# A change to a kernel

A Trainium2 kernel in raw Bass. Each change is traced through the code before it is run; then its result is given, and at the end why.

## The inputs

From the reference program:

~~~python
kernel_name = 'mk_flamingo_gated_d2_seqx_r8_73eee4'
~~~

The reference program's inputs, by name, type and shape:

~~~text
x: float32 [4, 256, 512]
ctx_4096: float32 [4, 64, 512]
mask_1x1xSxS2_ff0: float32 [1, 1, 256, 64]
g_xattn: float32 [2]
g_ffn: float32 [2]
L0_xattn_Wq: float32 [512, 4096]
L0_xattn_Wk: float32 [512, 512]
L0_xattn_Wv: float32 [512, 512]
L0_xattn_Wo: float32 [4096, 512]
L0_ffn_Wg: float32 [1376, 512]
L0_ffn_Wu: float32 [1376, 512]
L0_ffn_Wd: float32 [512, 1376]
L0_ffn_ag: float32 [1376]
L0_ffn_au: float32 [1376]
L0_ffn_ad: float32 [512]
L1_xattn_q_proj_w: float32 [4096, 512]
L1_xattn_k_proj_w: float32 [1024, 512]
L1_xattn_v_proj_w: float32 [1024, 512]
L1_xattn_o_proj_w: float32 [512, 4096]
L1_xattn_q_norm_w: float32 [128]
L1_xattn_k_norm_w: float32 [128]
L1_ffn_W_gate: float16 [1792, 512]
L1_ffn_W_up: float16 [1792, 512]
L1_ffn_W_down: float16 [512, 1792]
~~~

## The kernel

This version passes the check below. Parts that the changes do not touch are left out, as marked.

~~~python
from contextlib import ExitStack
import concourse.bass as bass
from concourse import mybir
F32 = mybir.dt.float32
F32R = mybir.dt.float32r
F16 = mybir.dt.float16
ALU = mybir.AluOpType
ACT = mybir.ActivationFunctionType
AX_X = mybir.AxisListType.X
P = 128
BATCH, SEQ, DM = 4, 256, 512
CTX = 64
HD = 128
HEADS = 32
KV0, KV1 = 4, 8
KC = DM // P
NT = BATCH * SEQ // P
TB = SEQ // P
KVL0 = SEQ + CTX
# ... lines 20 to 30 left out
NF0, NF1 = F0_PAD // P, F1 // P
def flamingo_two_layers(nc, x, ctxT, mask, g_xattn, g_ffn, wq0, wk0, wv0, wo0, wg0T, wu0T, wd0T,
                        ag, au, ad, wq1T, wk1T, wv1T, wo1T, qnorm, knorm, wg1T, wu1T, wd1T, out):
    ctx = ExitStack()
    def sem(name):
        return ctx.enter_context(nc.semaphore(name))
    def sb(stack, name, shape, dt=F32):
        return stack.enter_context(nc.sbuf_tensor(name, shape, dt))
    def f32(ap):
        return ap.bitcast(F32)
    with ctx:
        x_sb = sb(ctx, "x_sb", [P, NT, DM])
        xT_hi = sb(ctx, "xT_hi", [P, KC, NT * P], F32R)
        xT_lo = sb(ctx, "xT_lo", [P, KC, NT * P], F32R)
# ... lines 45 to 49 left out
        ln_out = sb(ctx, "ln_out", [P, 4, DM])
# ... lines 51 to 67 left out
        ad_row = sb(ctx, "ad_row", [P, DM])
        tgad = sb(ctx, "tgad", [P, DM])
# ... lines 70 to 72 left out
        wo_hi = sb(r0, "wo_hi", [P, 2, 2, DM], F32R)
        wo_lo = sb(r0, "wo_lo", [P, 2, 2, DM], F32R)
# ... lines 75 to 81 left out
        qT_hi = sb(r0, "qT_hi", [P, 4, 2 * SEQ], F32R)
        qT_lo = sb(r0, "qT_lo", [P, 4, 2 * SEQ], F32R)
        prob = sb(r0, "prob", [P, 2, 4, NCH0 * P])
        pT_hi = sb(r0, "pT_hi", [P, NCH0, 2 * SEQ], F32R)
        pT_lo = sb(r0, "pT_lo", [P, 2, 2 * SEQ], F32R)
        oT_hi = sb(r0, "oT_hi", [P, 2 * SEQ], F32R)
        oT_lo = sb(r0, "oT_lo", [P, 2 * SEQ], F32R)
# ... lines 89 to 93 left out
        def ffn_buffers(n, parts, behind=0):
# ... lines 95 to 98 left out
            for part in parts:
                t["gu_" + part] = sb(r, f"gu{n}_{part}", [P, 2, 2, KC, P], F32R)
            t["wd_hi"] = sb(r, f"wd{n}_hi", [P, 2, DM], F32R)
            if n == 0:
                sb(r, "wo_hi_odd_pairs", [P, 2, DM])
            t["s"] = sb(r, f"silu{n}", [P, 2, 2 * SEQ])
            if n == 0:
                sb(r, "wo_lo_odd_pairs", [P, 2, DM])
                t["wd_lo"] = sb(r, f"wd{n}_lo", [P, 2, DM], F32R)
# ... lines 108 to 115 stand in the diff
        ffn_t = [ffn_buffers(0, ("hi", "lo")), ffn_buffers(1, ("hi",), behind=2 * VW + K1 + 3 * Q1 + 4 * L1)]
        r1 = ExitStack()
        vw_hi = sb(r1, "vw_hi", [P, 2, 2, 2, DM], F32R)
        vw_lo = sb(r1, "vw_lo", [P, 2, 2, 2, DM], F32R)
        kq = sb(r1, "kq", [P, K1 + 2 * Q1], F32R)
        k1 = kq[:, 0:K1].rearrange("p (g b r n) -> p g b r n", g=2, b=BATCH, r=2)
        q1T_hi = kq[:, K1:K1 + Q1].rearrange("p (h n) -> p h n", h=GH1)
        q1T_2hi = kq[:, K1 + Q1:K1 + 2 * Q1].rearrange("p (h n) -> p h n", h=GH1)
        q1T_lo = sb(r1, "q1T_lo", [P, GH1, SEQ], F32R)
# ... lines 125 to 129 left out
        wo1_hi = sb(r1, "wo1_hi", [P, GH1, DM], F32R)
        wo1_lo = sb(r1, "wo1_lo", [P, GH1, DM], F32R)
# ... lines 132 to 139 left out
        p1T_hi = sb(r1, "p1T_hi", [P, 2, SEQ], F32R)
        p1T_lo = sb(r1, "p1T_lo", [P, 2, SEQ], F32R)
# ... lines 142 to 151 left out
        def bank(name):
            return ctx.enter_context(nc.psum_tensor(name, [P, 512], F32))
        bank_ss = ctx.enter_context(nc.psum_tensor("bank_s", [P, 3, 512], F32))
        bank_s = [bank_ss[:, 0, :], bank_ss[:, 1, :]]
# ... lines 156 to 159 left out
        ffn_g = [(bank_s[0], bank_s[1]), (bank_a, bank_s[0])]
        ffn_u = [(bank_o, bank_a), (bank_b, bank_s[1])]
        ffn_acc = [(*bank_t, bank_b), (*bank_t, bank_o)]
# ... lines 163 to 182 left out
        a_q, a_qhi, a_qlo = sem("a_q"), sem("a_q_hi"), sem("a_q_lo")
        a_s, a_max, a_exp = sem("a_scores"), sem("a_max"), sem("a_exp")
        a_rec, a_gain, a_dup = sem("a_recip"), sem("a_gain"), sem("a_dup")
        a_t, a_thi, a_tlo = sem("a_pT"), sem("a_pT_hi"), sem("a_pT_lo")
        a_pv, a_ohi, a_olo = sem("a_pv"), sem("a_o_hi"), sem("a_o_lo")
        a_wo, a_acc = sem("a_wo"), sem("a_acc")
        a_k, a_khi, a_klo = sem("a_k"), sem("a_k_hi"), sem("a_k_lo")
        a_vT, a_vTc = sem("a_vT"), sem("a_vT_copied")
        a_v, a_vhi, a_vlo = sem("a_v"), sem("a_v_hi"), sem("a_v_lo")
# ... lines 192 to 197 stand in the diff
        b_q, b_qhi, b_qlo, b_q2 = sem("b_q"), sem("b_q_hi"), sem("b_q_lo"), sem("b_q_twice_hi")
        b_ss, b_var, b_rms = sem("b_q_ss"), sem("b_q_var"), sem("b_q_rms")
        b_s, b_cross, b_add, b_log, b_mask = sem("b_scores"), sem("b_q_k_lo"), sem("b_added"), sem("b_logit"), sem("b_masked")
        b_max, b_sub, b_exp = sem("b_max"), sem("b_sub"), sem("b_exp")
        b_sum, b_rec, b_norm = sem("b_sum"), sem("b_recip"), sem("b_norm")
        b_t, b_thi, b_tlo = sem("b_pT"), sem("b_pT_hi"), sem("b_pT_lo")
        b_w, b_whi, b_wlo = sem("b_vw"), sem("b_vw_hi"), sem("b_vw_lo")
        b_o, b_acc = sem("b_out"), sem("b_acc")
        b_kr, b_krs, b_kss = sem("b_krow"), sem("b_krow_copied_and_squared"), sem("b_k_ss")
# ... lines 207 to 220 left out
        def ffn_order(nf):
            yield from (("gu", 0), ("gu", 1), ("wd", 0), ("gu", 2), ("wd", 1))
            for m in range(2 * nf):
                if m + 3 < 2 * nf:
                    yield "gu", m + 3
                if m + 2 < 2 * nf:
                    yield "wd", m + 2
        def add_ffn(n, wg, wu, wd):
            nf, at = NFS[n], {}
            part = "lo" if n == 0 else "hi"
            for what, m in ffn_order(nf):
                f, k = m % nf, len(stream)
                v = slot(k) if n == 0 else slot16(k)
                at[what, m] = k
# ... lines 235 to 237 left out
                else:
                    dmas = [(v[:, 0:DM], wd[f * P:(f + 1) * P, :])]
                stream.append((dmas, F[n][f"{what}_{part}"], m + 1))
            return at
        NFS = (NF0, NF1)
# ... lines 243 to 261 left out
        for n, (dmas, _, _) in enumerate(stream):
# ... lines 263 to 267 left out
        def load_kv(sp, n):
            if 1 <= n <= KV0:
                sp.wait_ge(a_wkv_lo, n)
            elif n > KV0:
# ... lines 272 to 276 left out
        def _(sp):
            x_rows = x.rearrange("(t p) d -> t p d", p=P)
            def load_x(t):
                sp.dma_start(x_sb[:, t, :], x_rows[t]).then_inc(s_x[t], 16)
# ... lines 281 to 293 left out
            for dst, src in ((gates[:, 0:2], g_xattn.rearrange("(a n) -> a n", a=1).broadcast_to([P, 2])),
# ... lines 295 to 297 left out
                             (ad_row[:, :], ad.rearrange("(a n) -> a n", a=1).broadcast_to([P, DM]))):
# ... lines 299 to 314 left out
            for t in range(NT):
                sp.wait_ge(F[1]["x"], t + 1)
                sp.dma_start(o_rows[t], x_sb[:, t, :]).then_inc(s_out, 16)
            sp.wait_ge(s_out, 16 * NT)
        def ve_ln_sums(ve, t, x_ready):
            x_ready(t)
            ve.bn_stats(ln_stats[:, t, :], x_sb[:, t, :]).then_inc(l_stats, 1)
        def ve_ln_stats(ve, k, b, x_ready):
            for t in (2 * b, 2 * b + 1):
                ve_ln_sums(ve, t, x_ready)
            ve_ln_var(ve, k, b)
# ... lines 326 to 332 left out
        def po_ln(po, k, b):
            po.wait_ge(l_var, BATCH * k + b + 1)
            po.tensor_tensor(ln_rstd[:, 2 * b:2 * b + 2], ln_var[:, 2 * b:2 * b + 2], neg_half[:, 0:2],
                             ALU.pow).then_inc(l_rstd, 1)
        def ve_ln_moments(ve, b):
            for t in (2 * b, 2 * b + 1):
                ve_ln_sums(ve, t, lambda t: x_after[0](ve, t))
# ... lines 340 to 347 left out
        def po_ln_bias(po, k, b, nmean_done):
            po.wait_ge(l_var, BATCH * k + b + 1)
            po.tensor_tensor(ln_bias[:, 2 * b:2 * b + 2], ln_mv[:, 2 * b:2 * b + 2, 0], neg_one[:, 0:2],
                             ALU.mult).then_inc(l_nmean, 1)
            po_ln(po, k, b)
            po.wait_ge(l_nmean, nmean_done)
            po.wait_ge(l_rstd, BATCH * k + b + 1)
            po.tensor_tensor(ln_bias[:, 2 * b:2 * b + 2], ln_bias[:, 2 * b:2 * b + 2], ln_rstd[:, 2 * b:2 * b + 2],
                             ALU.mult).then_inc(l_bias, 1)
        def ac_ln_norm_tile(ac, k, t, bias_done):
# ... lines 358 to 362 left out
            ac.activation(ln_out[:, t % 4, :], x_sb[:, t, :], ACT.Identity, bias=ln_bias[:, t:t + 1],
# ... lines 364 to 367 left out
        def ve_ln_norm(ve, k, b):
            ve.wait_ge(l_rstd, BATCH * k + b + 1)
            if BATCH * k + b >= 2:
                ve.wait_ge(l_tr, NT * k + 2 * b - 2)
            for t in (2 * b, 2 * b + 1):
                ve.tensor_scalar(ln_out[:, t % 4, :], x_sb[:, t, :], ln_mv[:, t, 0:1], ln_rstd[:, t:t + 1],
                                 ALU.subtract, ALU.mult).then_inc(l_xn, 1)
        def pe_ln_tile(pe, k, t, bank):
            pe.wait_ge(l_xn, NT * k + t + 1)
            for c in range(KC):
                mm = pe.transpose(bank[:, c * P:(c + 1) * P], ln_out[:, t % 4, c * P:(c + 1) * P], ident[:, :])
            mm.then_inc(l_tr, 1)
        def pe_ln(pe, k, b, banks):
            for t in (2 * b, 2 * b + 1):
                pe_ln_tile(pe, k, t, banks[t % 2])
        def ac_ln_tile(ac, k, t, bank):
            ac.wait_ge(l_tr, NT * k + t + 1)
            ac.activation(xT_hi[:, :, t * P:(t + 1) * P], bank[:, :].rearrange("p (c n) -> p c n", c=KC),
                          ACT.Copy).then_inc(l_hi, 1)
        def ac_ln(ac, k, b, banks):
            for t in (2 * b, 2 * b + 1):
                ac_ln_tile(ac, k, t, banks[t % 2])
        def ve_ln_lo(ve, k, b, banks):
            for t in (2 * b, 2 * b + 1):
                ve.wait_ge(l_hi, NT * k + t + 1)
                ve.tensor_tensor(xT_lo[:, :, t * P:(t + 1) * P], banks[t % 2][:, :].rearrange("p (c n) -> p c n", c=KC),
                                 f32(xT_hi[:, :, t * P:(t + 1) * P]), ALU.subtract).then_inc(l_lo, 1)
# ... lines 395 to 398 left out
        x_after = (lambda eng, t: eng.wait_ge(s_x[t], 16),
                   lambda eng, t: eng.wait_ge(a_acc, 4 * (KV0 * UNITS0 - BATCH + t // TB) + TB + t % TB + 1 + 2),
                   lambda eng, t: eng.wait_ge(F[0]["x"], t + 1),
                   lambda eng, t: eng.wait_ge(b_acc, 1 + 2 * BATCH * KV1 - NT + t + 1))
        def project(pe, out_ap, lhs, rhs, chunks=range(KC), first=True, last=True):
            (l_h, l_l), (r_h, r_l) = lhs, rhs
            for c in chunks:
                passes = [(l_h, r_h), (l_h, r_l)] + ([(l_l, r_h)] if l_l else [])
                for n, (a, b) in enumerate(passes):
                    mm = pe.matmul(out_ap, a(c), b(c), start=first and c == chunks[0] and n == 0,
                                   stop=last and c == chunks[-1] and n == len(passes) - 1)
            return mm
# ... lines 411 to 413 left out
        def pe_q(pe, g, blk, part, bank=bank_a, evacuated=0):
            par, slot_, hh, half = (blk // 4) % 2, blk % 4, blk % 2, blk % 4 // 2
# ... lines 416 to 420 left out
            mm = project(pe, bank[:, :],
                         (lambda c: wq_hi[:, par, c, hh * HD:(hh + 1) * HD], lambda c: wq_lo[:, par, c, hh * HD:(hh + 1) * HD]),
                         (lambda c: xT_hi[:, c, half * 512:(half + 1) * 512], lambda c: xT_lo[:, c, half * 512:(half + 1) * 512]),
                         chunks=Q_PARTS[part], first=part == 0, last=part == 1)
            if part == 1:
                mm.then_inc(a_q, 1)
        def pe_scores(pe, g, i, j):
# ... lines 428 to 438 left out
            q0 = (b % 2) * SEQ + c * P
            for n, (q, kk) in enumerate(((qT_hi, k_hi), (qT_hi, k_lo), (qT_lo, k_hi))):
                mm = pe.matmul(bank_s[j % 2][:, 0:KVL0], q[:, s, q0:q0 + P], kk[:, b, :], start=n == 0, stop=n == 2)
            mm.then_inc(a_s, 1)
# ... lines 443 to 452 left out
        def pe_pT(pe, g, i, step, last):
# ... lines 454 to 456 left out
            if step == 1 and i - 1 in VT_JOBS and not last:
                pe.wait_ge(a_vTc, per_g(3, g) + 3 + VT_JOBS.index(i - 1) + 1)
            if i - 1 in K_JOBS and not last and step > 0 and pT_bank[step] is job_bank_of(i - 1):
                pe.wait_ge(a_klo, per_g(3, g) + 3 + K_JOBS.index(i - 1) + 1)
            if i - 1 in V_JOBS and not last and step > 0 and pT_bank[step] is v_bank_of(i - 1):
                pe.wait_ge(a_vlo, per_g(BATCH, g) + BATCH + V_JOBS.index(i - 1) + 1)
# ... lines 463 to 466 left out
            for j in range(4):
                mm = pe.transpose(pT_bank_of(i, step, last)[:, j * P:(j + 1) * P], pT_chunk(i, j, c), ident[:, :])
            mm.then_inc(a_t, 1)
        def pe_pv(pe, g, i, last):
            b, done, bank = i % 4, per_g(3 * UNITS0, g) + 3 * i, pv_bank_of(i, last)
            pe.wait_ge(a_olo, per_g(UNITS0, g) + i + 1)
            pe.wait_ge(a_tlo, done + 1)
            pe.matmul(bank[:, :], v_hi[:, b, 2], pT_hi[:, 2], start=True, stop=False)
            pe.matmul(bank[:, :], v_lo[:, b, 2], pT_hi[:, 2], start=False, stop=False)
            for c in range(2):
                pe.wait_ge(a_thi, done + c + 2)
                pe.matmul(bank[:, :], v_hi[:, b, c], pT_hi[:, c], start=False, stop=False)
                pe.matmul(bank[:, :], v_lo[:, b, c], pT_hi[:, c], start=False, stop=False)
                pe.wait_ge(a_tlo, done + c + 2)
                mm = pe.matmul(bank[:, :], v_hi[:, b, c], pT_lo[:, c], start=False, stop=c == 1)
            mm.then_inc(a_pv, 1)
        def pe_wo(pe, g, i, hh):
            par = (i // 4) % 2
# ... lines 485 to 488 left out
            for c in range(TB):
                pe.wait_ge(a_acc, per_g(4 * UNITS0, g) + 4 * i + 2 * hh + c + 1)
                q0 = hh * SEQ + c * P
                for n, (o, w) in enumerate(((oT_hi, wo_hi), (oT_hi, wo_lo), (oT_lo, wo_hi))):
                    mm = pe.matmul(wo_bank[c][:, :], o[:, q0:q0 + P], w[:, par, hh, :], start=n == 0, stop=n == 2)
                mm.then_inc(a_wo, 1)
        def kv_rhs(n):
            if n < 2:
                return (lambda c: xT_hi[:, c, n * 512:(n + 1) * 512], lambda c: xT_lo[:, c, n * 512:(n + 1) * 512])
# ... lines 498 to 500 left out
        VT_JOBS, K_JOBS, V_JOBS = (8, 9, 10), (12, 13, 14), (12, 13, 14, 15)
# ... lines 502 to 504 left out
        def job_bank_of(i):
            return bank_t[1] if i == K_CTX_UNIT else bank_t[0]
        def v_bank_of(i):
            return bank_t[0] if i == K_CTX_UNIT else bank_t[1]
        def pe_k(pe, bank, n):
            project(pe, bank[:, :] if n < 2 else bank[:, 0:BATCH * CTX],
                    (lambda c: wkv_hi[:, 0, c, :], lambda c: wkv_lo[:, 0, c, :]), kv_rhs(n)).then_inc(a_k, 1)
        def pe_vT(pe, bank, n):
            project(pe, bank[:, :] if n < 2 else bank[:, 0:BATCH * CTX],
                    (lambda c: wkv_hi[:, 1, c, :], lambda c: wkv_lo[:, 1, c, :]), kv_rhs(n)).then_inc(a_vT, 1)
        def pe_v(pe, bank, b):
            for q in range(NCH0):
                mm = pe.transpose(bank[:, q * P:(q + 1) * P], vT[:, b, q, :], ident[:, :])
            mm.then_inc(a_v, 1)
        def pe_jobs0(pe, g, i):
            if i == VT_JOBS[0]:
                pe.wait_ge(a_wkv_lo, g + 2)
            if i in VT_JOBS:
                pe_vT(pe, job_bank, KV_ORDER[VT_JOBS.index(i)])
            if i in K_JOBS and i != K_CTX_UNIT:
                pe_k(pe, job_bank, K_LOOP[K_JOBS.index(i)])
            if i in V_JOBS:
                if i == V_JOBS[0]:
                    pe.wait_ge(a_vTc, per_g(3, g) + 6)
                pe_v(pe, v_bank_of(i), V_JOBS.index(i))
        def pe_unit0(pe, g, i, last):
# ... lines 531 to 544 left out
            if i == K_CTX_UNIT and not last:
                pe_k(pe, job_bank_of(i), 2)
# ... lines 547 to 570 left out
        def pe_tail0_ffn(pe, g):
# ... lines 572 to 578 left out
            pe_gu_half(pe, 0, 0, 0, SEQ, NT + 4)
            pe_gu_half(pe, 0, 1, 1, SEQ, NT + 4)
        WARM = 44
        def pe_k_hi_first(pe, bank, c0, c1, last):
            cols = slice(c0 % 512, (c1 - 1) % 512 + 1)
            pe.wait_ge(l_hi, c1 // P)
            for c in range(KC):
                for k, w in enumerate((wkv_hi, wkv_lo)):
                    pe.matmul(bank[:, cols], w[:, 0, c, :], xT_hi[:, c, c0:c1], start=c == 0 and k == 0, stop=False)
            pe.wait_ge(l_lo, c1 // P)
            for c in range(KC):
                mm = pe.matmul(bank[:, cols], wkv_hi[:, 0, c, :], xT_lo[:, c, c0:c1], start=False, stop=c == KC - 1)
            if last:
                mm.then_inc(a_k, 1)
# ... lines 593 to 647 left out
        def split_hi(ac, dst, src, done):
            ac.activation(dst, src, ACT.Copy).then_inc(done, 1)
# ... lines 650 to 668 left out
        def ac_q(ac, g, blk, bank=bank_a):
            ac.wait_ge(a_q, per_g(UNITS0, g) + blk + 1)
            ac.activation(qT_hi[:, blk % 4, :], bank[:, :], ACT.Copy, scale=SCALE).then_inc(a_qhi, 1)
# ... lines 672 to 674 left out
        def k_dst(t, n):
            if n < 2:
                return t[:, 2 * n:2 * n + 2, 0:SEQ]
            return t[:, :, SEQ:KVL0]
# ... lines 679 to 682 left out
        def ac_k(ac, g, step, bank, n):
            ac.wait_ge(a_k, per_g(3, g) + step + 1)
            ac.activation(k_dst(k_hi, n), k_src(bank, n), ACT.Copy).then_inc(a_khi, 1)
        def ac_vT(ac, g, step, bank, n):
            ac.wait_ge(a_vT, per_g(3, g) + step + 1)
            if n < 2:
                ac.activation(vT[:, 2 * n:2 * n + 2, 0:2, :], bank[:, :].rearrange("p (b t n) -> p b t n", b=2, t=2),
                              ACT.Copy).then_inc(a_vTc, 1)
            else:
                src = bank[:, 0:BATCH * CTX].rearrange("p (b r n) -> p b r n", b=BATCH, r=1)
                ac.activation(vT[:, :, 2, :].rearrange("p b (r n) -> p b r n", r=2),
                              src.broadcast_to([P, BATCH, 2, CTX]), ACT.Copy).then_inc(a_vTc, 1)
        def v_src(bank):
            return bank[:, 0:NCH0 * P].rearrange("p (t n) -> p t n", t=NCH0)
        def ac_v(ac, g, b, bank):
            ac.wait_ge(a_v, per_g(BATCH, g) + b + 1)
            ac.activation(v_hi[:, b, :, :], v_src(bank), ACT.Copy).then_inc(a_vhi, 1)
        def ac_wkv(ac, k, dst, done):
            ac.wait_ge(s_kvst, 32 * k + 32)
            split_hi(ac, dst[:, :, :, :], kv_stage[:, :, :, :], done)
        def ac_pT(ac, g, i, step, last):
            ac.wait_ge(a_t, per_g(3 * UNITS0, g) + 3 * i + step + 1)
            ac.activation(pT_hi[:, PT_ORDER[step], :], pT_bank_of(i, step, last)[:, :], ACT.Copy).then_inc(a_thi, 1)
        def ac_o(ac, g, i, last):
            ac.wait_ge(a_pv, per_g(UNITS0, g) + i + 1)
            ac.activation(oT_hi[:, :], pv_bank_of(i, last)[:, :], ACT.Copy).then_inc(a_ohi, 1)
# ... lines 709 to 717 stand in the diff
                ac_exp(ac, g, i + 1, 2)
                ac_exp(ac, g, i + 1, 3)
            if i % 4 == 1 and not (last and p + 1 >= PAIRS0):
                ac_wo(ac, g, p + 1)
            if i % 4 == 2 and not (last and p + 2 >= PAIRS0):
                ac_wq(ac, g, p + 2)
            if i == 4 and not last:
                ac.wait_ge(a_k, per_g(3, g) + 3)
# ... lines 726 to 729 left out
            if not last:
                if i in VT_JOBS:
                    ac_vT(ac, g + 1, VT_JOBS.index(i), job_bank, KV_ORDER[VT_JOBS.index(i)])
                if i in K_JOBS and i != K_CTX_UNIT:
                    ac_k(ac, g + 1, K_JOBS.index(i), job_bank, K_LOOP[K_JOBS.index(i)])
                if i in V_JOBS:
                    ac_v(ac, g + 1, V_JOBS.index(i), v_bank_of(i))
# ... lines 737 to 774 left out
        def ve_gain(ve, g, i):
# ... lines 776 to 778 left out
            ve.tensor_scalar(gain[:, i % 2, :], rinv[:, :], tg[:, 0:1], None, ALU.mult).then_inc(a_gain, 1)
        def ve_q(ve, g, blk, bank=bank_a):
            ve.wait_ge(a_qhi, per_g(UNITS0, g) + blk + 1)
            ve.scalar_tensor_tensor(out=qT_lo[:, blk % 4, :], in0=bank[:, :], scalar=SCALE,
                                    in1=f32(qT_hi[:, blk % 4, :]), op0=ALU.mult, op1=ALU.subtract).then_inc(a_qlo, 1)
        def ve_k(ve, g, step, bank, n):
            ve.wait_ge(a_khi, per_g(3, g) + step + 1)
            ve.tensor_tensor(k_dst(k_lo, n), k_src(bank, n), f32(k_dst(k_hi, n)), ALU.subtract).then_inc(a_klo, 1)
        def ve_v(ve, g, b, bank):
            ve.wait_ge(a_vhi, per_g(BATCH, g) + b + 1)
            ve.tensor_tensor(v_lo[:, b, :, :], v_src(bank), f32(v_hi[:, b, :, :]), ALU.subtract).then_inc(a_vlo, 1)
        def ve_add0(ve, g, i, hh, c):
# ... lines 791 to 796 left out
            ve.scalar_tensor_tensor(out=x_sb[:, t, :], in0=wo_bank[c][:, :], scalar=gain[:, i % 2, j:j + 1],
                                    in1=x_sb[:, t, :], op0=ALU.mult, op1=ALU.add).then_inc(a_acc, 1)
        def ve_pT(ve, g, i, step, last):
            c, bank = PT_ORDER[step], pT_bank_of(i, step, last)
            ve.wait_ge(a_thi, per_g(3 * UNITS0, g) + 3 * i + step + 1)
            if c < 2:
                ve.tensor_tensor(pT_lo[:, c, :], bank[:, :], f32(pT_hi[:, c, :]), ALU.subtract).then_inc(a_tlo, 1)
            else:
                ve.tensor_tensor(pT_hi[CTX:P, c, :], bank[CTX:P, :], f32(pT_hi[CTX:P, c, :]),
                                 ALU.subtract).then_inc(a_tlo, 1)
        def ve_o(ve, g, i, last):
            ve.wait_ge(a_ohi, per_g(UNITS0, g) + i + 1)
            ve.tensor_tensor(oT_lo[:, :], pv_bank_of(i, last)[:, :], f32(oT_hi[:, :]), ALU.subtract).then_inc(a_olo, 1)
        def ve_unit0(ve, g, i, last):
            ve_max(ve, g, i + 1, 2)
            ve_max(ve, g, i + 1, 3)
            if i - 1 == K_CTX_UNIT and not last:
                ve_k(ve, g + 1, K_JOBS.index(i - 1), job_bank_of(i - 1), 2)
# ... lines 815 to 824 left out
            if not last:
                if i in K_JOBS and i != K_CTX_UNIT:
                    ve_k(ve, g + 1, K_JOBS.index(i), job_bank, K_LOOP[K_JOBS.index(i)])
                if i in V_JOBS:
                    ve_v(ve, g + 1, V_JOBS.index(i), v_bank_of(i))
            ve_add0(ve, g, i, 0, 0)
            ve_add0(ve, g, i, 0, 1)
        def ve_tail0(ve, g):
            def x1(t):
                x_after[1](ve, t)
# ... lines 835 to 873 left out
            ve_ln_stats(ve, 1, 1, x1)
# ... lines 875 to 886 left out
        def split_lo(po, dst, src, hi, done):
            po.tensor_tensor(dst, src, f32(hi), ALU.subtract).then_inc(done, 1)
# ... lines 889 to 905 left out
        def po_dup(po, g, i):
            po.wait_ge(a_exp, per_g(4 * UNITS0, g) + 4 * i + 4 + 2)
            po.tensor_tensor(prob[:, i % 2, :, KVL0:NCH0 * P], prob[:, i % 2, :, SEQ:KVL0],
                             ones[:, 0:1].rearrange("p (j n) -> p j n", n=1).broadcast_to([P, 4, CTX]),
                             ALU.mult).then_inc(a_dup, 1)
# ... lines 911 to 935 left out
        def steps(eng, nf, step):
            for half in range(2):
                first, end = half * nf, (half + 1) * nf
                for m in range(first, first + 3):
                    step(m, m, 0, 0)
                rounds = (min(end - 2, 2 * nf - 4) - first - 2) // 2
# ... lines 942 to 946 left out
        def ffn_ln(n, ms):
            for k, b, at in [(2 * n + 1, 2, 0)] + [(2, 0, NFS[0])] * (n == 0):
                if at <= ms <= at + 2:
                    return ([(k, b), (k, b + 1)] if ms == at else []), ((k, b + ms - at - 1) if ms > at else None)
            return [], None
        def pe_gu(pe, n, m, ms):
            t, s = ffn_t[n], F[n]
            par, half = ms % 2, ms // NFS[n]
            pe.wait_ge(s["gu_lo" if n == 0 else "gu_hi"], m + 1)
            pe.wait_ge(s["h"], m + 1)
            for w, banks, done in ((0, ffn_g[n], s["gate"]), (1, ffn_u[n], s["up"])):
                def part(name):
                    return (lambda c: t[name][:, par, w, c, :]) if name in t else None
                project(pe, banks[par][:, :], (part("gu_hi"), part("gu_lo")),
                        (lambda c: xT_hi[:, c, half * 512:(half + 1) * 512],
                         lambda c: xT_lo[:, c, half * 512:(half + 1) * 512])).then_inc(done, 1)
# ... lines 963 to 965 left out
        def pe_gu_hi(pe, n, ms, w, c0):
            t, bank, cols = ffn_t[n], (ffn_g, ffn_u)[w][n][ms % 2], slice(c0, c0 + SEQ)
            names = ["gu_hi"] + ["gu_lo"] * (n == 0)
            for c in range(KC):
                for k, name in enumerate(names):
                    pe.matmul(bank[:, cols], t[name][:, ms % 2, w, c, :], xT_hi[:, c, cols],
                              start=c == 0 and k == 0, stop=False)
        def pe_gu_gate_hi(pe, n, m, ms, c0):
            pe.wait_ge(F[n]["gu_lo" if n == 0 else "gu_hi"], m + 1)
            pe.wait_ge(F[n]["h"], m + 1)
            pe_gu_hi(pe, n, ms, 0, c0)
        def pe_gu_rest(pe, n, m, ms, c0, lo_done):
            t, cols = ffn_t[n], slice(c0, c0 + SEQ)
            pe.wait_ge(l_lo, lo_done)
            pe_gu_hi(pe, n, ms, 1, c0)
            for w, banks, done in ((0, ffn_g[n], F[n]["gate"]), (1, ffn_u[n], F[n]["up"])):
                for c in range(KC):
                    mm = pe.matmul(banks[ms % 2][:, cols], t["gu_hi"][:, ms % 2, w, c, :], xT_lo[:, c, cols],
                                   start=False, stop=c == KC - 1)
                if c0:
                    mm.then_inc(done, 1)
        def pe_down(pe, n, m, ms):
            nf, t, s = NFS[n], ffn_t[n], F[n]
            par, f, half = ms % 2, ms % nf, ms // nf
            pe.wait_ge(s["h_lo"], m + 1)
            pe.wait_ge(s["wd_lo" if n == 0 else "wd_hi"], m + 1)
            passes = [("h_hi", "wd_hi"), ("h_lo", "wd_hi")] + ([("h_hi", "wd_lo")] if n == 0 else [])
            for q in range(4):
                if f == 0 and half == 1:
                    pe.wait_ge(s["x"], q + 1)
                for k, (h, w) in enumerate(passes):
                    mm = pe.matmul(ffn_acc[n][q][:, :], t[h][:, par, q * P:(q + 1) * P], t[w][:, par, :],
                                   start=f == 0 and k == 0, stop=f == nf - 1 and k == len(passes) - 1)
                if f == nf - 1:
# ... lines 1000 to 1008 stand in the diff
                if finish:
                    pe.wait_ge(F[n]["h_lo"], m + 1)
                    pe_ln(pe, *finish, (ffn_g[n][ms % 2], ffn_u[n][ms % 2]))
                if ms == 0:
                    x_done(pe)
                pe_down(pe, n, m, ms)
                if finish:
                    pe.wait_ge(l_lo, NT * finish[0] + 2 * finish[1] + 2)
            steps(pe, NFS[n], step)
        def ac_gu(ac, n, m, ms, it, per):
            t, s = ffn_t[n], F[n]
# ... lines 1020 to 1023 left out
            ac.activation(t["gu_hi"][:, ms % 2], gu_view(slot(k) if n == 0 else slot16(k)),
                          ACT.Copy).then_inc(s["gu_hi"], 1)
        def ac_wd(ac, n, m, ms, it, per):
            nf, t, s = NFS[n], ffn_t[n], F[n]
            k = ffn_at[n]["wd", ms]
            chunk_wait(ac, k, per, it)
            if ms >= 2:
                half, f = divmod(ms - 2, nf)
                if f == nf - 1:
                    ac.wait_ge(s["acc"], 4 * (half + 1))
                else:
                    ac.wait_ge(s["down"], m - 1 - half)
            ac.activation(t["wd_hi"][:, ms % 2, :], (slot(k) if n == 0 else slot16(k))[:, 0:DM],
                          ACT.Copy).then_inc(s["wd_hi"], 1)
        def ac_silu(ac, n, m, ms):
            t, s = ffn_t[n], F[n]
            half = ms // NFS[n]
            ac.wait_ge(s["gate"], m + 1)
            scale = ag_sb[:, bass.ds(m - half * NFS[n], 1)] if n == 0 else 1.0
# ... lines 1043 to 1048 stand in the diff
            ac_wd(ac, n, 0, 0, 0, 0)
            ac_silu(ac, n, 0, 0)
            ac_gu(ac, n, 2, 2, 0, 0)
            ac_wd(ac, n, 1, 1, 0, 0)
            def step(m, ms, it, per):
# ... lines 1054 to 1060 stand in the diff
                if ms + 2 < total:
                    ac_wd(ac, n, m + 2, ms + 2, it, per)
                if n == 0 and ms == total - 3:
                    ac_wkv1(ac, 0, wk1_hi)
                if n == 0 and ms == total - 2:
                    ac_wq1(ac, 0, 0, 0)
                    ac_wq1(ac, 0, 0, 1)
                if n == 0 and ms == total - 1:
                    ac_wkv1(ac, 1, wv1_hi)
# ... lines 1070 to 1072 left out
        def ve_h(ve, n, m, ms):
            t, s = ffn_t[n], F[n]
            half, par = ms // NFS[n], ms % 2
            ve.wait_ge(s["up"], m + 1)
            ve.wait_ge(s["silu"], m + 1)
            if n == 0:
                ve.scalar_tensor_tensor(out=t["h"][:, par, :], in0=ffn_u[n][par][:, :],
                                        scalar=au_sb[:, bass.ds(m - half * NFS[n], 1)], in1=t["s"][:, par, :],
                                        op0=ALU.mult, op1=ALU.mult).then_inc(s["h"], 1)
            else:
                ve.tensor_tensor(t["h"][:, par, :], ffn_u[n][par][:, :], t["s"][:, par, :], ALU.mult).then_inc(s["h"], 1)
# ... lines 1084 to 1101 stand in the diff
                                            in1=x_sb[:, tile, :], op0=ALU.mult, op1=ALU.add).then_inc(s["x"], 1)
        def ve_ffn(ve, n, after_first=lambda eng: None):
            nf = NFS[n]
            ve_h(ve, n, 0, 0)
            after_first(ve)
            def step(m, ms, it, per):
# ... lines 1108 to 1115 stand in the diff
                    ve_ln_norm(ve, k, b)
                if ms % nf == nf - 1:
                    ve_ffn_x(ve, n, ms // nf)
            steps(ve, nf, step)
        def po_gu(po, m, ms):
            t, s = ffn_t[0], F[0]
            po.wait_ge(s["gu_hi"], m + 1)
            split_lo(po, t["gu_lo"][:, ms % 2], gu_view(slot(ffn_at[0]["gu", ms])), t["gu_hi"][:, ms % 2], s["gu_lo"])
        def po_wd(po, m, ms):
            t, s = ffn_t[0], F[0]
            po.wait_ge(s["wd_hi"], m + 1)
            split_lo(po, t["wd_lo"][:, ms % 2, :], slot(ffn_at[0]["wd", ms])[:, 0:DM], t["wd_hi"][:, ms % 2, :],
                     s["wd_lo"])
        def po_ffn(po, n):
            total = 2 * NFS[n]
            if n == 0:
                po_wd(po, 0, 0)
# ... lines 1133 to 1140 stand in the diff
                    po_wkv(po, wk1_hi, wk1_lo, b_wkv_hi, b_wkv_lo, 1)
                if n == 0 and ms == total - 2:
                    po_wq1(po, 0, 0, 0)
                    po_wq1(po, 0, 0, 1)
                if n == 0 and ms == total - 1:
# ... lines 1146 to 1152 stand in the diff
                steps(po, NFS[n], step)
            else:
                step(0, 0, 0, 0)
        UNITS1 = 2 * BATCH
        WK_UNIT, WV_UNIT = 0, 3
        KROW_UNIT, KT_UNITS, V1_UNITS = 2, (4, 6), (1, 5)
        def place1(h, i):
            return h ^ (i % 2)
        def nth(jj, i):
# ... lines 1162 to 1164 left out
        def pe_q1(pe, jj, i, part):
# ... lines 1166 to 1168 left out
            for hh in range(2):
                mm = project(pe, (bank_a, bank_b)[part][:, hh * SEQ:(hh + 1) * SEQ],
                             (lambda k: wq1_hi[:, part, k, hh * HD:(hh + 1) * HD],
                              lambda k: wq1_lo[:, part, k, hh * HD:(hh + 1) * HD]),
                             (lambda k: xT_hi[:, k, b * SEQ:(b + 1) * SEQ], lambda k: xT_lo[:, k, b * SEQ:(b + 1) * SEQ]))
            mm.then_inc(b_q, 1)
        def kq_moving(i, h, c, twice):
            k_at = (i // BATCH % 2 * BATCH + i % BATCH) * 2 * CTX
            q_at = K1 + twice * Q1 + h * SEQ + c * P
            base = kq[:, k_at:k_at + P]
            return bass.AP(base.tensor, base.offset, [base.ap[0], [q_at - k_at, 2], [1, P]])
        def s1_block(i, h, c):
            at = place1(h, i) % 2 * 2 * P
            return bank_ss[:, h // 2 + c, at:at + 2 * P]
        def pe_s1(pe, jj, i, part, first=False):
# ... lines 1184 to 1190 left out
            for h in (2 * part, 2 * part + 1):
                for c in range(TB):
                    for lo, q in enumerate((q1T_hi, q1T_lo)):
                        mm = pe.matmul(s1_block(i, h, c), q[:, h, c * P:(c + 1) * P], kq_moving(i, h, c, lo),
                                       start=lo == 0, stop=lo == 1)
            mm.then_inc(b_s, 1)
        p1T_even = (p1T_hi, p1T_lo)
        p1T_odd = tuple(t[:, :, :, :].rearrange("p w c n -> p w (c n)")[:, :, 0:SEQ] for t in (wk1_hi, wk1_lo))
        def pe_p1T(pe, jj, i, last):
# ... lines 1200 to 1204 left out
            if i - 1 in KT_UNITS and not last:
                pe.wait_ge(b_klo, 2 * jj + 3 + KT_UNITS.index(i - 1))
            for hp in range(2):
                for c in range(TB):
                    at = c * GH1 + 2 * hp
                    mm = pe.transpose(t1_bank[:, (hp * TB + c) * P:(hp * TB + c + 1) * P],
                                      prob1n[:, at:at + 2, :].rearrange("p a n -> p (a n)"), ident[:, :])
            mm.then_inc(b_t, 1)
        def pe_vw(pe, jj, n, h, first=False):
# ... lines 1214 to 1219 left out
            at = (h % 2) * CTX
            v = [t[:, n % 2].rearrange("p r n -> p (r n)")[:, at:at + 2 * CTX] for t in (v1_hi, v1_lo)]
            for k, (a, w) in enumerate(((v[0], wo1_hi), (v[0], wo1_lo), (v[1], wo1_hi))):
                mm = pe.matmul(w1_bank[:, :], a, w[:, h, :], start=k == 0, stop=k == 2)
            mm.then_inc(b_w, 1)
        def pe_o1(pe, jj, i, c, buf=p1T_even):
# ... lines 1226 to 1230 left out
            for hp in range(2):
                for k, (p, w) in enumerate(((buf[0], vw_hi), (buf[0], vw_lo), (buf[1], vw_hi))):
                    mm = pe.matmul(o1_bank[:, :], p[:, hp, c * P:(c + 1) * P], w[:, i // 2 % 2, i % 2, hp, :],
                                   start=hp == 0 and k == 0, stop=hp == 1 and k == 2)
            mm.then_inc(b_o, 1)
        def pe_krow(pe, pair, bank):
            pe.wait_ge(b_wkv_lo, 2 * pair + 1)
            for c in range(2):
                mm = project(pe, bank[:, c * 2 * HD:(c + 1) * 2 * HD],
                             (lambda k: cT_hi[:, k, c * P:(c + 1) * P], lambda k: cT_lo[:, k, c * P:(c + 1) * P]),
                             (lambda k: wk1_hi[:, :, k, :], lambda k: wk1_lo[:, :, k, :]))
            mm.then_inc(b_kr, 1)
        def pe_v1(pe, g, parity, bank):
            pe.wait_ge(b_wkv_lo, g + 2 - parity)
            project(pe, bank[:, 0:BATCH * CTX],
                    (lambda k: wv1_hi[:, parity, k, :], lambda k: wv1_lo[:, parity, k, :]),
                    (lambda k: cT_hi[:, k, :], lambda k: cT_lo[:, k, :])).then_inc(b_v, 1)
        def pe_kT(pe, pair, parity, bank):
            pe.wait_ge(b_kn, pair + 1)
            for c in range(2):
                mm = pe.transpose(bank[:, c * P:(c + 1) * P], k_row[:, c, parity, :], ident[:, :])
            mm.then_inc(b_kT, 1)
        def pe_unit1(pe, jj, i, last):
# ... lines 1254 to 1266 left out
            if not last:
# ... lines 1268 to 1271 left out
                if i in KT_UNITS:
                    pe_kT(pe, jj + 1, KT_UNITS.index(i), t1_bank)
# ... lines 1274 to 1292 left out
        def pe_tail1_ffn(pe, jj):
# ... lines 1294 to 1310 left out
            pe_gu_gate_hi(pe, 1, 0, 0, SEQ)
            pe_p1T(pe, jj, 7, True)
            pe_gu_rest(pe, 1, 0, 0, SEQ, x1)
            pe_o1(pe, jj, 7, 0, p1T_odd)
            pe_gu_half(pe, 1, 1, 1, SEQ, x1)
# ... lines 1316 to 1318 left out
        def pe_attn1(pe):
            pe.wait_ge(F[0]["h"], 2 * NF0 + 2)
# ... lines 1321 to 1323 left out
            pe.wait_ge(F[0]["x"], NT)
# ... lines 1325 to 1351 left out
        def ac_q1_hi(ac, jj, i, part):
            src = (bank_a, bank_b)[part][:, :].rearrange("p (h n) -> p h n", h=2)
            ac.wait_ge(b_q, 2 * nth(jj, i) + part + 1)
            ac.activation(q1T_hi[:, 2 * part:2 * part + 2, :], src, ACT.Copy).then_inc(b_qhi, 1)
        def ac_q1_twice(ac, jj, i, part):
            ac.wait_ge(b_qhi, 2 * nth(jj, i) + part + 1)
            ac.activation(q1T_2hi[:, 2 * part:2 * part + 2, :], f32(q1T_hi[:, 2 * part:2 * part + 2, :]), ACT.Copy,
# ... lines 1359 to 1362 left out
        def ac_p1T(ac, jj, i, buf=p1T_even):
            ac.wait_ge(b_t, nth(jj, i) + 1)
            ac.activation(buf[0][:, :, :], t1_bank[:, :].rearrange("p (h n) -> p h n", h=2), ACT.Copy).then_inc(b_thi, 1)
        def vw_halves(n, h):
            for half in range(2):
                rows = slice(half * CTX, (half + 1) * CTX)
                yield rows, (n % 2, half ^ (h % 2), h // 2)
        def ac_vw(ac, jj, n, h):
            ac.wait_ge(b_w, jj * 16 + n * 4 + h + 1)
            for rows, (a, b, c) in vw_halves(n, h):
                ac.activation(vw_hi[rows, a, b, c, :], w1_bank[rows, :], ACT.Copy).then_inc(b_whi, 1)
# ... lines 1374 to 1377 left out
        def ac_cross(ac, jj, i, part, first=False):
# ... lines 1379 to 1381 left out
            ac.activation(s1_logit(i, part), s1_scores(part, 1), ACT.Copy).then_inc(b_cross, 1)
        def ac_exp1(ac, jj, i, first=False):
# ... lines 1384 to 1390 left out
        def ac_krow(ac, pair, bank):
            rows = bank[:, :].rearrange("p (c w n) -> p c w n", c=2, w=2)
            ac.wait_ge(b_kr, pair + 1)
            ac.activation(k_row[:, :, :, :], rows, ACT.Copy)
            ac.activation(k_sq[:, :, :, :], rows, ACT.Square).then_inc(b_krs, 1)
        def ac_v1(ac, g, bank):
            ac.wait_ge(b_v, g + 1)
            for dst, src in v1_copies(v1_hi, bank[:, 0:BATCH * CTX]):
                ac.activation(dst, src, ACT.Copy).then_inc(b_vhi, 1)
# ... lines 1400 to 1487 left out
        def ac_attn1(ac):
            ac_krow(ac, 0, kv1_bank)
            ac_v1(ac, 0, bank_s[0])
            ac.wait_ge(F[0]["x"], NT)
# ... lines 1492 to 1519 left out
        def ve_q1(ve, jj, i, part):
            ve.wait_ge(b_qhi, 2 * nth(jj, i) + part + 1)
            ve.tensor_tensor(q1T_lo[:, 2 * part:2 * part + 2, :],
                             (bank_a, bank_b)[part][:, :].rearrange("p (h n) -> p h n", h=2),
                             f32(q1T_hi[:, 2 * part:2 * part + 2, :]), ALU.subtract).then_inc(b_qlo, 1)
        def ve_p1T(ve, jj, i, buf=p1T_even):
            ve.wait_ge(b_thi, nth(jj, i) + 1)
            ve.tensor_tensor(buf[1][:, :, :], t1_bank[:, :].rearrange("p (h n) -> p h n", h=2), f32(buf[0][:, :, :]),
                             ALU.subtract).then_inc(b_tlo, 1)
        def ve_s1(ve, jj, i, part):
            n = 2 * nth(jj, i) + part + 1
            ve.wait_ge(b_cross, n)
            for h in (2 * part, 2 * part + 1):
                for c in range(TB):
                    gram = s1_block(i, h, c)[:, P:2 * P]
                    at = place1(h, i)
                    mm = ve.scalar_tensor_tensor(out=gram, in0=gram, scalar=1.0, in1=ident[:, :], op0=ALU.mult,
                                                 op1=ALU.mult, accum_out=q_ss[:, c, at:at + 1])
            mm.then_inc(b_ss, 1)
# ... lines 1539 to 1552 left out
        def ve_vw(ve, jj, n, h):
            at = jj * 32 + n * 8 + 2 * h
            for half, (rows, (a, b, c)) in enumerate(vw_halves(n, h)):
                ve.wait_ge(b_whi, at + half + 1)
                ve.tensor_tensor(vw_lo[rows, a, b, c, :], w1_bank[rows, :], f32(vw_hi[rows, a, b, c, :]),
                                 ALU.subtract).then_inc(b_wlo, 1)
        def ve_add1(ve, jj, i, c):
            t = TB * (i % BATCH) + c
            ve.wait_ge(b_o, 2 * nth(jj, i) + c + 1)
            ve.scalar_tensor_tensor(out=x_sb[:, t, :], in0=o1_bank[:, :], scalar=tg[:, 1:2],
                                    in1=x_sb[:, t, :], op0=ALU.mult, op1=ALU.add).then_inc(b_acc, 1)
        def ve_kss(ve, pair):
# ... lines 1565 to 1567 left out
            ve.tensor_scalar(k_var[:, :], k_ss[:, :], 1.0 / HD, EPS, ALU.mult, ALU.add).then_inc(b_kvar, 1)
        def ve_knorm(ve, pair):
            ve.wait_ge(b_krms, pair + 1)
            rows = k_row[:, :, :, :].rearrange("p c w n -> p (c w) n")
            ve.tensor_tensor(rows, rows, wide(k_rms[:, :], HD), ALU.mult).then_inc(b_kn, 1)
        def ve_v1(ve, g, bank):
            ve.wait_ge(b_vhi, g * 2 + 2)
            for (dst, src), (hi, _) in zip(v1_copies(v1_lo, bank[:, 0:BATCH * CTX]),
                                           v1_copies(v1_hi, bank[:, 0:BATCH * CTX])):
                ve.tensor_tensor(dst, src, f32(hi), ALU.subtract).then_inc(b_vlo, 1)
        def ve_kT(ve, pair, parity, bank):
            ve.wait_ge(b_khi, 2 * pair + parity + 1)
            ve.scalar_tensor_tensor(out=k1[:, parity, :, 1, :],
                                    in0=bank[:, 0:BATCH * CTX].rearrange("p (b n) -> p b n", b=BATCH),
                                    scalar=kscale[:, 0:1], in1=f32(k1[:, parity, :, 0, :]), op0=ALU.mult,
                                    op1=ALU.subtract).then_inc(b_klo, 1)
# ... lines 1584 to 1686 left out
        def po_pow(po, out_ap, in_ap, done, wait, value):
            po.wait_ge(wait, value)
            po.tensor_tensor(out_ap, in_ap, neg_half[:, 0:in_ap.shape[1]], ALU.pow).then_inc(done, 1)
        def po_rms(po, jj, i):
            po_pow(po, q_rms[:, :], q_var[:, :], b_rms, b_var, nth(jj, i) + 1)
        def po_log_rms(po, jj, i):
            po.wait_ge(b_rms, nth(jj, i) + 1)
            po.wait_ge(b_add, 2 * nth(jj, i) + 2)
            po.tensor_tensor(logit[:, i % 2], logit[:, i % 2], wide(q_rms[:, :], CTX), ALU.mult).then_inc(b_log, 1)
# ... lines 1696 to 1700 left out
        def po_log_sub(po, jj, i):
            po.wait_ge(b_max, nth(jj, i) + 1)
            po.tensor_tensor(logit[:, i % 2], logit[:, i % 2], wide(mx1[:, :], CTX), ALU.subtract).then_inc(b_sub, 1)
        def po_norm1(po, jj, i, first=False):
# ... lines 1705 to 1707 left out
            po.tensor_tensor(prob1n[:, :, :], prob1[:, :, :], wide(rinv1[:, :], CTX), ALU.mult).then_inc(b_norm, 1)
# ... lines 1709 to 1777 left out
        def _(po):
# ... lines 1779 to 1804 left out
        def _(ac):
# ... lines 1806 to 1854 left out
        def _(ve):
# ... lines 1856 to 1880 left out
            ve.scalar_tensor_tensor(out=kscale[:, :], in0=qn_w[:, :], scalar=SCALE, in1=kn_w[:, :], op0=ALU.mult,
                                    op1=ALU.mult).then_inc(s_ksc, 1)
            ve.wait_ge(s_tg, 1)
            ve.tensor_scalar(tgad[:, :], ad_row[:, :], tg[:, 2:3], None, ALU.mult).then_inc(F[0]["tgad"], 1)
            ve.wait_ge(s_ksc, 1)
            ve.wait_ge(F[0]["tgad"], 1)
# ... lines 1887 to 1895 left out
        def _(pe):
# ... lines 1897 to 1937 left out
~~~

## The check

Each version is built for the chip and then run in the instruction-level simulator with its race detector on. The run must end, and the outputs must be finite and agree with the reference within bounds. A version can fail by a data race, a semaphore race, a deadlock, NaN or inf, wrong values, a read of memory that it has not written, or a refusal by the build. The simulator fills memory that was never written with NaN and refuses most reads of bytes that still belong to an earlier tile.

## Change 1, to the kernel above

~~~diff
--- before.py
+++ after.py
@@ -108,8 +108,6 @@
             t["h"] = sb(r, f"h{n}", [P, 2, 2 * SEQ])
             t["h_hi"] = sb(r, f"h{n}_hi", [P, 2, 2 * SEQ], F32R)
             t["h_lo"] = sb(r, f"h{n}_lo", [P, 2, 2 * SEQ], F32R)
-            if n == 0:
-                t["scaled"] = sb(r, "scaled", [P, 2, DM])
             r.close()
             return t
         VW, Q1, L1, K1 = 8 * DM, GH1 * SEQ, TB * GH1 * CTX, 2 * BATCH * 2 * CTX
@@ -192,6 +190,8 @@
         F = [{k: sem(f"f{n}_{k}") for k in ("gu_hi", "wd_hi", "gate", "up", "silu", "h", "h_hi", "h_lo", "down",
                                              "acc", "x") + ("gu_lo", "wd_lo", "tgad", "scaled") * (n == 0)}
              for n in range(2)]
+        e_gate, e_up = sem("last_gate"), sem("last_up")
+        e_silu, e_h, e_hhi, e_hlo = sem("last_silu"), sem("last_h"), sem("last_h_hi"), sem("last_h_lo")
         b_wq_hi, b_wq_lo = sem("b_wq_hi"), sem("b_wq_lo")
         b_wo_hi, b_wo_lo = sem("b_wo_hi"), sem("b_wo_lo")
         b_wkv_hi, b_wkv_lo = sem("b_wkv_hi"), sem("b_wkv_lo")
@@ -709,9 +709,9 @@
         def ac_unit0(ac, g, i, last):
             p = i // 4
             if i - 1 == K_CTX_UNIT and not last:
+                ac_k(ac, g + 1, K_JOBS.index(i - 1), job_bank_of(i - 1), 2)
                 ac_exp(ac, g, i + 1, 2)
                 ac_exp(ac, g, i + 1, 3)
-                ac_k(ac, g + 1, K_JOBS.index(i - 1), job_bank_of(i - 1), 2)
             for step in range(3):
                 ac_pT(ac, g, i, step, last)
             if not (i - 1 == K_CTX_UNIT and not last):
@@ -1000,9 +1000,43 @@
                     mm.then_inc(s["acc"], 1)
             if f != nf - 1:
                 mm.then_inc(s["down"], 1)
+        LAST1 = 2 * NF1 - 1
+        def last_cols(part):
+            return slice(part * SEQ, (part + 1) * SEQ)
+        def pe_gu_last(pe):
+            t, par = ffn_t[1], LAST1 % 2
+            pe.wait_ge(F[1]["gu_hi"], LAST1 + 1)
+            pe.wait_ge(F[1]["h"], LAST1 + 1)
+            for part in range(2):
+                at = 512 + part * SEQ
+                for w, banks, done in ((0, ffn_g[1], e_gate), (1, ffn_u[1], e_up)):
+                    project(pe, banks[par][:, last_cols(part)], (lambda c: t["gu_hi"][:, par, w, c, :], None),
+                            (lambda c: xT_hi[:, c, at:at + SEQ], lambda c: xT_lo[:, c, at:at + SEQ])).then_inc(done, 1)
+        def pe_down_tile(pe, ms, q, last):
+            t = ffn_t[1]
+            for h in ("h_hi", "h_lo"):
+                mm = pe.matmul(ffn_acc[1][q][:, :], t[h][:, ms % 2, q * P:(q + 1) * P], t["wd_hi"][:, ms % 2, :],
+                               start=False, stop=last and h == "h_lo")
+            if last:
+                mm.then_inc(F[1]["acc"], 1)
+        def pe_down_last(pe):
+            pe.wait_ge(F[1]["wd_hi"], LAST1 + 1)
+            pe.wait_ge(F[1]["h_lo"], LAST1)
+            for part in range(2):
+                for q in (2 * part, 2 * part + 1):
+                    pe_down_tile(pe, LAST1 - 1, q, False)
+                pe.wait_ge(e_hlo, part + 1)
+                for q in (2 * part, 2 * part + 1):
+                    pe_down_tile(pe, LAST1, q, True)
         def pe_ffn(pe, n, x_done, begin):
             begin(pe)
             def step(m, ms, it, per):
+                if n == 1 and ms == LAST1 - 1:
+                    pe_gu_last(pe)
+                    return
+                if n == 1 and ms == LAST1:
+                    pe_down_last(pe)
+                    return
                 _, finish = ffn_ln(n, ms)
                 if 2 <= ms + 1 < 2 * NFS[n]:
                     pe_gu(pe, n, m + 1, ms + 1)
@@ -1043,6 +1077,14 @@
             ac.activation(t["s"][:, ms % 2, :], ffn_g[n][ms % 2][:, :], ACT.Silu, scale=scale).then_inc(s["silu"], 1)
             ac.wait_ge(s["h"], m + 3)
             ac.activation(t["h_hi"][:, ms % 2, :], t["h"][:, ms % 2, :], ACT.Copy).then_inc(s["h_hi"], 1)
+        def ac_silu_last(ac):
+            t, par = ffn_t[1], LAST1 % 2
+            for part in range(2):
+                cols = last_cols(part)
+                ac.wait_ge(e_gate, part + 1)
+                ac.activation(t["s"][:, par, cols], ffn_g[1][par][:, cols], ACT.Silu).then_inc(e_silu, 1)
+                ac.wait_ge(e_h, part + 1)
+                ac.activation(t["h_hi"][:, par, cols], t["h"][:, par, cols], ACT.Copy).then_inc(e_hhi, 1)
         def ac_ffn(ac, n, x_done):
             total = 2 * NFS[n]
             x_done(ac)
@@ -1054,7 +1096,9 @@
                 _, finish = ffn_ln(n, ms)
                 if finish:
                     ac_ln(ac, *finish, (ffn_g[n][ms % 2], ffn_u[n][ms % 2]))
-                if ms + 1 < total:
+                if n == 1 and ms + 1 == LAST1:
+                    ac_silu_last(ac)
+                elif ms + 1 < total:
                     ac_silu(ac, n, m + 1, ms + 1)
                 if ms + 3 < total:
                     ac_gu(ac, n, m + 3, ms + 3, it, per)
@@ -1084,18 +1128,27 @@
             ve.wait_ge(s["h_hi"], m + 1)
             ve.tensor_tensor(t["h_lo"][:, par, :], t["h"][:, par, :], f32(t["h_hi"][:, par, :]),
                              ALU.subtract).then_inc(s["h_lo"], 1)
+        def ve_h_last(ve):
+            t, par = ffn_t[1], LAST1 % 2
+            for part in range(2):
+                cols = last_cols(part)
+                ve.wait_ge(e_up, part + 1)
+                ve.wait_ge(e_silu, part + 1)
+                ve.tensor_tensor(t["h"][:, par, cols], ffn_u[1][par][:, cols], t["s"][:, par, cols],
+                                 ALU.mult).then_inc(e_h, 1)
+                ve.wait_ge(e_hhi, part + 1)
+                ve.tensor_tensor(t["h_lo"][:, par, cols], t["h"][:, par, cols], f32(t["h_hi"][:, par, cols]),
+                                 ALU.subtract).then_inc(e_hlo, 1)
         def ve_ffn_x(ve, n, half):
             t, s = ffn_t[n], F[n]
             for q in range(4):
                 tile = 4 * half + q
                 ve.wait_ge(s["acc"], tile + 1)
                 if n == 0:
-                    if tile >= 2:
-                        ve.wait_ge(s["x"], tile - 1)
-                    ve.tensor_tensor(t["scaled"][:, q % 2, :], ffn_acc[n][q][:, :], tgad[:, :],
+                    ve.tensor_tensor(ffn_acc[n][q][:, :], ffn_acc[n][q][:, :], tgad[:, :],
                                      ALU.mult).then_inc(s["scaled"], 1)
                     ve.wait_ge(s["scaled"], tile + 1)
-                    ve.tensor_tensor(x_sb[:, tile, :], x_sb[:, tile, :], t["scaled"][:, q % 2, :],
+                    ve.tensor_tensor(x_sb[:, tile, :], ffn_acc[n][q][:, :], x_sb[:, tile, :],
                                      ALU.add).then_inc(s["x"], 1)
                 else:
                     ve.scalar_tensor_tensor(out=x_sb[:, tile, :], in0=ffn_acc[n][q][:, :], scalar=tg[:, 3:4],
@@ -1108,8 +1161,15 @@
                 begin, finish = ffn_ln(n, ms)
                 if finish:
                     ve_ln_lo(ve, *finish, (ffn_g[n][ms % 2], ffn_u[n][ms % 2]))
-                if ms + 1 < 2 * nf:
+                if begin and ms == 0:
+                    ve_ln_stats(ve, *begin[0], lambda t: x_after[begin[0][0]](ve, t))
+                if n == 1 and ms + 1 == LAST1:
+                    ve_h_last(ve)
+                elif ms + 1 < 2 * nf:
                     ve_h(ve, n, m + 1, ms + 1)
+                if begin and ms == 0:
+                    ve_ln_norm(ve, *begin[0])
+                    begin = begin[1:]
                 for k, b in begin:
                     ve_ln_stats(ve, k, b, lambda t: x_after[k](ve, t))
                 for k, b in begin:
@@ -1133,8 +1193,16 @@
                 po_gu(po, 2, 2)
                 po_wd(po, 1, 1)
             def step(m, ms, it, per):
+                begin, _ = ffn_ln(n, ms)
+                if begin and ms == 0:
+                    po_ln(po, *begin[0])
+                    begin = begin[1:]
                 if n == 0 and ms + 3 < total:
                     po_gu(po, m + 3, ms + 3)
+                if ms == 0:
+                    for k, b in begin:
+                        po_ln(po, k, b)
+                    begin = []
                 if n == 0 and ms + 2 < total:
                     po_wd(po, m + 2, ms + 2)
                 if n == 0 and ms == total - 3:
@@ -1146,7 +1214,6 @@
                     po_wkv(po, wv1_hi, wv1_lo, b_wkv_hi, b_wkv_lo, 2)
                     po_wo1(po, 0, 0, 0)
                     po_wo1(po, 0, 0, 1)
-                begin, _ = ffn_ln(n, ms)
                 for k, b in begin:
                     po_ln(po, k, b)
             if n == 0:
~~~

### Trace

1. Hunks in order.
   - `scaled` leaves the FFN-0 buffers.
   - Six semaphores are added: `e_gate`, `e_up`, `e_silu`, `e_h`, `e_hhi`, `e_hlo`.
   - `ac_unit0` moves `ac_k` ahead of two `ac_exp` calls.
   - PE gains `pe_gu_last`, `pe_down_tile` and `pe_down_last`, and the steps `LAST1 - 1` and `LAST1` are replaced.
   - ACT gains `ac_silu_last`, called when `ms + 1 == LAST1`.
   - DVE gains `ve_h_last`; `ve_ffn_x` for n=0 now multiplies in place in PSUM; layer-norm stats move ahead of `ve_h` at `ms == 0`.
   - Pool moves `po_ln` ahead of `po_gu` and `po_wd` at `ms == 0`.

2. Removal of `scaled`. It was the last allocation before `r.close()`, so no other FFN-0 buffer shifts, and space only shrinks. The removed wait `ve.wait_ge(s["x"], tile - 1)` guarded reuse of its two slots, which no longer exist. Closed.

3. In-place PSUM multiply. `ve.tensor_tensor(ffn_acc[n][q][:, :], ffn_acc[n][q][:, :], tgad[:, :], ...)` has one PSUM input, one SBUF input and an fp32 PSUM output. The second op reads PSUM and `x_sb`. Each instruction has one PSUM tensor input, which is legal. The read-after-write is held by `ve.wait_ge(s["scaled"], tile + 1)`. Could PE overwrite the bank early? For half 1, `pe.wait_ge(s["x"], q + 1)` comes first, and `x` is raised by the second op. Closed.

4. `ac_k` moved. It waits on `a_k`, raised by `pe_k` in PE's unit `K_CTX_UNIT`; ACT is then in the next unit. Could `pe_k` sit behind scores that need the two later exps? The lines around `pe_unit0` are left out. The printed call shows `pe_k` issued in the earlier unit, and no printed line ties it to `ac_exp(i + 1, 2)`. No cycle appears.

5. Layer-norm move at `ms == 0`. For n=0, `ffn_ln` gives `[(1,2),(1,3)]`. DVE order becomes stats(1,2), h(1), norm(1,2), stats(1,3), norm(1,3). Pool order becomes `po_ln(1,2)`, `po_gu(3)`, `po_ln(1,3)`, `po_wd(2)`. `po_gu(3)` waits for ACT `gu(3)`, which follows `silu(1)`, whose wait needs h(1); h(1) does not wait for Pool's later work. norm(1,2) needs `l_rstd`, produced before `po_gu(3)`. The counts `BATCH * k + b + 1` keep their order. For n=1, Pool runs `step(0, 0, 0, 0)` and issues both in order. No deadlock.

6. Step indices. In half 1 the rounds are `(2nf - 4 - nf - 2) // 2`, starting at nf+3, so they end near 2nf-3. Steps 2nf-2 and 2nf-1 therefore lie outside the printed round count (part of `steps` is left out). The replacements land on `LAST1 - 1` and `LAST1`.

7. Counts in the last step. The wait `F[1]["h"] >= LAST1 + 1` matches `ac.wait_ge(s["h"], m + 3)`: an offset of two, so h of `LAST1 - 2` is done. That frees both parity-1 banks, and `t["s"]` too. `wd_hi >= LAST1 + 1` and `h_lo >= LAST1` cover both weights and h of `LAST1 - 1`. `down` loses its last increment, but the last `ac_wd` is `LAST1`, whose wait is for an earlier down. `acc` rises in q order 0,1,2,3, as `ve_ffn_x` expects. `h_hi` and `h_lo` parity 1 were last read by down of `LAST1 - 2`, issued before `pe_gu_last`; the Trainium skill's tensor engine page says matmuls complete in program order, so `e_up >= 1` covers that.

8. The flags. `project` starts each part with `start=True`. Part 1's start clears the bits of the whole bank, but part 0 is already finished and data is not cleared. `(lambda ..., None)` is handled by `if l_l`. `pe_down_tile` uses `start=False` onto accumulators begun at f == 0. Values hold.

9. The banks. `par = LAST1 % 2 = 1`, so gate uses `ffn_g[1][1]`, which is `bank_s[0]`, and up uses `ffn_u[1][1]`, which is `bank_s[1]`. PE issues gate part 0 to `bank_s[0]` columns 0:256 and raises `e_gate` to 1; up part 0 to `bank_s[1]` 0:256 raises `e_up` to 1; then gate part 1 to `bank_s[0]` 256:512 and up part 1 to `bank_s[1]` 256:512.

10. Does anything hold PE between the parts? `pe_gu_last` waits only before the loop, on `gu_hi` and `h`. Inside the loop there is no wait on `e_silu` or `e_h`. At `e_gate = 1`, ACT may run `ac.activation(t["s"][:, par, cols], ffn_g[1][par][:, cols], ACT.Silu)`, a read of `bank_s[0]` on all 128 partitions. PE's gate part 1 writes the same bank and the same quadrants, with only different columns. Likewise `ve.tensor_tensor(t["h"][:, par, cols], ffn_u[1][par][:, cols], ...)` reads `bank_s[1]` after `e_up >= 1` and `e_silu >= 1`, while PE writes up part 1 there.

11. Do disjoint columns save it? The Trainium skill's PSUM page says two engines on one bank and quadrant at once collide, whether or not the bytes are the same, and that the guard must be per bank and quadrant. Bytes alone do not overlap, so a byte-wise detector would stay quiet. In time, up part 0 (eight 256-column matmuls) separates `e_gate = 1` from gate part 1, so the silu could be finished by then; ACT, though, may still be held by the previous `h_hi` copy, and no semaphore orders the pair.

12. Neighbouring code on the same point. `pe_q1` raises `b_q` only after both halves of a bank. `pe_gu_rest` raises `done` only `if c0`, after the second half. `ve_v1` waits `b_vhi >= g * 2 + 2`, both ACT copies, before its first subtract. `ve_vw` does overlap ACT on one bank, but on rows 0:64 against 64:128, different quadrants. The new split is the only printed place where a bank is handed to a reader while PE still has writes due in it.

13. The rest of the tail. `pe_down_last` writes `bank_t` and `bank_o`, while DVE and ACT use `bank_s`. `ve_ffn_x` reads accumulator q only after its `acc`, and PE has no later write to that bank. Those are ordered.

14. Forecast: the buffers, counts, flags and queue orders hold. The one fault is the unordered pair on `bank_s[0]` (PE gate part 1 against ACT silu part 0) and its twin on `bank_s[1]` with DVE. A check by bank should report a PSUM conflict; the doubt is whether it counts disjoint columns.

Verdict before the run: it fails with a data race (chance of passing: 36 in 100).

### Result

The version failed with a data race.

~~~text
PsumBankConflict: PSUM bank conflict (core 0): Activation READ(bank_s) and the earlier PE WRITE(bank_s) both use PSUM bank 0, partitions 0-31, and nothing orders them: the earlier instruction is PE instruction #8600 and engine Activation is only synchronized with PE instructions through #8584.
Prior Instruction I-18427 :  PE Matmult out=[dt.float32@bank_s_set+256:[[1536, 128], [1, 256]]] in=[dt.float32r@xT_lo_set+3840:[[4096, 128], [1, 256]], dt.float32r@gu1_hi_set+1408:[[2048, 128], [1, 128]]] start_tensor_calc=False stop_tensor_calc=True tile_size=(128, 128) tile_position=(0, 0)  update:S[last_gate]++1
Current Instruction I-4324 : ACT Activation wait:S[last_gate]>=1 out=[dt.float32@silu1_set+512:[[1024, 128], [1, 256]]] in=[dt.float32@bank_s_set:[[1536, 128], [1, 256]], 0, 1, 0] func=ActivationFunctionType.Silu  update:S[last_silu]++1
~~~

## Trying a fix

Steps 10 and 11 found it: ACT's silu waits `last_gate` >= 1, which orders it through PE #8584, while gate part 1's closing matmul #8600 writes PSUM bank 0 at offset 256. Part 1 needs other banks; `bank_s[1]` and DVE have the same fault.

~~~diff
--- before.py
+++ after.py
@@ -1007,9 +1007,9 @@
             t, par = ffn_t[1], LAST1 % 2
             pe.wait_ge(F[1]["gu_hi"], LAST1 + 1)
-            pe.wait_ge(F[1]["h"], LAST1 + 1)
             for part in range(2):
+                pe.wait_ge(F[1]["h"], LAST1 + 1 + part)
                 at = 512 + part * SEQ
                 for w, banks, done in ((0, ffn_g[1], e_gate), (1, ffn_u[1], e_up)):
-                    project(pe, banks[par][:, last_cols(part)], (lambda c: t["gu_hi"][:, par, w, c, :], None),
+                    project(pe, banks[par ^ part][:, last_cols(part)], (lambda c: t["gu_hi"][:, par, w, c, :], None),
                             (lambda c: xT_hi[:, c, at:at + SEQ], lambda c: xT_lo[:, c, at:at + SEQ])).then_inc(done, 1)
         def pe_down_tile(pe, ms, q, last):
@@ -1083,5 +1083,5 @@
                 cols = last_cols(part)
                 ac.wait_ge(e_gate, part + 1)
-                ac.activation(t["s"][:, par, cols], ffn_g[1][par][:, cols], ACT.Silu).then_inc(e_silu, 1)
+                ac.activation(t["s"][:, par, cols], ffn_g[1][par ^ part][:, cols], ACT.Silu).then_inc(e_silu, 1)
                 ac.wait_ge(e_h, part + 1)
                 ac.activation(t["h_hi"][:, par, cols], t["h"][:, par, cols], ACT.Copy).then_inc(e_hhi, 1)
@@ -1135,5 +1135,5 @@
                 ve.wait_ge(e_up, part + 1)
                 ve.wait_ge(e_silu, part + 1)
-                ve.tensor_tensor(t["h"][:, par, cols], ffn_u[1][par][:, cols], t["s"][:, par, cols],
+                ve.tensor_tensor(t["h"][:, par, cols], ffn_u[1][par ^ part][:, cols], t["s"][:, par, cols],
                                  ALU.mult).then_inc(e_h, 1)
                 ve.wait_ge(e_hhi, part + 1)
~~~

Part 1 goes to `bank_a` and `bank_b`, whose last readers, silu and h of `LAST1 - 1`, are finished once `F[1]["h"]` reaches `LAST1 + 2`; no later write touches `bank_s[0]` or `bank_s[1]`. That h depends only on the preceding PE step, so no cycle arises. The risks are the count's offset, taken from `ac_silu`'s `m + 3`, and a conflict hidden behind this one in the down tail. Both look small. Chance of passing: 88 in 100.

The patched version passed the check.

The pass confirms the cure: with `par ^ part`, PE writes nothing more into a bank handed to a reader, and the offset in `LAST1 + 1 + part` holds; the patched version was not run on a chip. Given up is part 1's overlap with h of `LAST1 - 1`. The forecast's "depends only on the preceding PE step" is too narrow: that h also waits for ACT's silu. The move of `ac_k` was not tested alone.

## Why change 1 failed

The rule comes from the Trainium skill's PSUM page: two engines are kept apart by bank and quadrant, not by address, so column halves of one bank need an order between them.

Before the change, the semaphore of an FFN gate or up bank was raised only after PE's last write into it for that step, and the wait on `h` in `pe_gu` kept the next gate or up write to that bank behind that step's readers, silu and h.

On a chip, the harm comes if the accesses overlap in time: `PSUM_COLLISION` and a spoiled read.

The trace in hindsight. The forecast was right. Step 10 decided it with the missing wait inside the loop, and step 11 supplied the bank-and-quadrant rule; its eight separating matmuls agree with the message: eight for up part 0, then gate part 1's own eight. The result settles the doubt in steps 11 and 14: disjoint columns do count. The twin on `bank_s[1]` is not named by the message; the patched version moves its part 1 to `bank_b`. Step 4 rested on the left-out body of `pe_unit0`, step 6 partly on left-out lines of `steps`. Step 12's "only printed place" is too wide: `pe_s1` raises `b_s` after part 0 while part 1 still has writes due in the same bank, `bank_ss[:, 1, :]`, and any wait between the two is in left-out lines.

To carry over. When one PSUM bank's work is split into column halves with a semaphore each, check that PE writes nothing more into that bank, in the quadrants that the first half's reader uses, until that reader has finished; disjoint columns do not separate the engines.
